# Cheaper PE gate that paces the edge gathers: the held matmul reads the old ring tile as bf16 over a full 128-column weight block

A Trainium2 kernel in Tile, reviewed for correctness before it was run.

## The reference

~~~python
import numpy as np
import jax
import jax.numpy as jnp
def _softmax(x, axis=-1):
    return jax.nn.softmax(x, axis=axis)
def _gelu(x):
    return jax.nn.gelu(x, approximate=True)
def _silu(x):
    return jax.nn.silu(x)
def _sigmoid(x):
    return jax.nn.sigmoid(x)
def _layernorm(x, axis=-1, eps=1e-05):
    m = jnp.mean(x, axis=axis, keepdims=True)
    v = jnp.var(x, axis=axis, keepdims=True)
    return (x - m) / jnp.sqrt(v + eps)
def _scatter_add(tgt, idx, src, axis=0):
    return tgt.at[idx].add(src)
def _segment_sum(src, seg, n):
    return jax.ops.segment_sum(src, seg, n)
kernel_name = 'mk_gnn_preln_d1_gnn_r8_3a1a56'
def setup_inputs(seed: int=0):
    np.random.seed(seed)
    _w = jnp.asarray
    def _rec_inputs():
        import jax
        import jax.numpy as jnp
        _gk = jax.random.key(seed)
        x = -0.0009044 + 1 * jax.random.normal(jax.random.fold_in(_gk, 1), (12500, 32), jnp.float32)
        src = jax.random.randint(jax.random.fold_in(_gk, 2), (400000,), 0, 12500, jnp.int32)
        dst = jax.random.randint(jax.random.fold_in(_gk, 3), (400000,), 0, 12500, jnp.int32)
        _o = jnp.argsort(dst, stable=True)
        src = src[_o]
        dst = dst[_o]
        edge_attr_32 = 0.000196303 + 1.00016 * jax.random.normal(jax.random.fold_in(_gk, 11), (400000, 32), jnp.float32)
        return (x, src, dst, edge_attr_32)
    x, src, dst, edge_attr_32 = _rec_inputs()
    def _L0_gnn_setup():
        import jax, jax.numpy as jnp
        import numpy as np
        N_NODES = 6250
        N_EDGES = 100000
        X_DIM = 32
        E_DIM = 32
        HID = 64
        OUT = 32
        key = jax.random.key(seed)
        ks = jax.random.split(key, 6)
        x = jax.random.normal(ks[0], (N_NODES, X_DIM), dtype=jnp.float32)
        edge_index = jax.random.randint(ks[1], (2, N_EDGES), 0, N_NODES, dtype=jnp.int64)
        edge_attr = jax.random.normal(ks[2], (N_EDGES, E_DIM), dtype=jnp.float32)
        in_dim = 2 * X_DIM + E_DIM
        W1 = jax.random.normal(ks[3], (in_dim, HID), dtype=jnp.float32) * (1.0 / np.sqrt(in_dim))
        b1 = jnp.zeros((HID,), dtype=jnp.float32)
        W2 = jax.random.normal(ks[4], (HID, OUT), dtype=jnp.float32) * (1.0 / np.sqrt(HID))
        b2 = jnp.zeros((OUT,), dtype=jnp.float32)
        return {'x': x, 'edge_index': edge_index, 'edge_attr': edge_attr, 'W1': W1, 'b1': b1, 'W2': W2, 'b2': b2}
    _L0_gnn_all = _L0_gnn_setup()
    _L0_gnn_in = {k: v for k, v in _L0_gnn_all.items() if k in ('W1', 'b1', 'W2', 'b2')}
    del _L0_gnn_all
    return {'x': x, 'src': src, 'dst': dst, 'edge_attr_32': edge_attr_32, 'L0_gnn_W1': _L0_gnn_in['W1'], 'L0_gnn_b1': _L0_gnn_in['b1'], 'L0_gnn_W2': _L0_gnn_in['W2'], 'L0_gnn_b2': _L0_gnn_in['b2']}
def reference(x, src, dst, edge_attr_32, L0_gnn_W1, L0_gnn_b1, L0_gnn_W2, L0_gnn_b2):
    import jax
    import jax.numpy as jnp
    def _L0_gnn_ref(x, edge_index, edge_attr, W1, b1, W2, b2):
        import jax, jax.numpy as jnp
        import numpy as np
        N_NODES = 6250
        N_EDGES = 100000
        X_DIM = 32
        E_DIM = 32
        HID = 64
        OUT = 32
        num_nodes = x.shape[0]
        rol, col = (edge_index[0], edge_index[1])
        e_feat = jnp.concatenate([x[rol], x[col], edge_attr], axis=-1)
        h = jax.nn.relu(e_feat @ W1 + b1)
        v = h @ W2 + b2
        x_cand = jax.ops.segment_max(v, col, num_segments=num_nodes)
        return jnp.maximum(x_cand, x[:, -v.shape[-1]:])
    edge_index = jnp.stack([src, dst])
    h = jnp.maximum(_layernorm(x, axis=-1), 0.0)
    x = x + _L0_gnn_ref(h, edge_index, edge_attr_32, L0_gnn_W1, L0_gnn_b1, L0_gnn_W2, L0_gnn_b2)
    return x
_drawn_inputs = setup_inputs
def setup_inputs(seed=0):
    import zlib
    import numpy as np
    out = dict(_drawn_inputs(seed))
    spreads = {'L0_gnn_b1': (0.0, 0.1), 'L0_gnn_b2': (0.0, 0.1)}
    factors = {}
    for name, (base, spread) in spreads.items():
        noise = np.random.default_rng([zlib.crc32(name.encode()), seed]).standard_normal(out[name].shape)
        drawn = base * np.exp(spread * noise) if base else spread * noise
        out[name] = jnp.asarray(drawn.astype(out[name].dtype))
    for name, factor in factors.items():
        out[name] = (out[name] * factor).astype(out[name].dtype)
    return out
~~~

## The kernel before

This version passed the check below.

~~~python
from contextlib import ExitStack
import concourse.bass as bass
import concourse.tile as tile
from concourse import mybir
from concourse.masks import make_identity
from concourse._compat import with_exitstack
F32 = mybir.dt.float32
F32R = mybir.dt.float32r
F16 = mybir.dt.float16
BF16 = mybir.dt.bfloat16
I32 = mybir.dt.int32
AF = mybir.ActivationFunctionType
ALU = mybir.AluOpType
AX = mybir.AxisListType
DRAM = bass.MemoryType.DRAM
PSUM = bass.MemoryType.PSUM
SP = mybir.EngineType.SP
PE = mybir.EngineType.PE
DVE = mybir.EngineType.DVE
ACT = mybir.EngineType.Activation
POOL = mybir.EngineType.Pool
P = 128
N = 12500
E = 400000
D = 32
HID = 64
NT = 98
NP = P * NT
NS = 4
W = 32
C = 512
J = C // P
K = C // D
NCH = 196
S = NCH * C
SE = E // NS
TS = S // P
EP = NS * S
KEYS = 4
LOAD = 4
A1 = 7
A0 = NT // A1
MM = 4
MMC = range(NCH - 1)
SOME = 3
AHEAD = 4
BLOCK = 14
NB = NCH // BLOCK
FIRST = 16
PIECE = 2 * A0
GP = 3
RING = 24
GATES = (0, 3, 6)
ROUND = 12582912.0
LOW = 1e30
BY_ACT = range(A1 - 2, A1)
ZERO = 392
WEIGHTS = 6 * HID + D + P + 1
EPS = 1e-5
def ap(t, offset, dims):
    return bass.AP(tensor=t.tensor, offset=t.offset + offset, ap=dims)
@with_exitstack
def gnn_kernel(ctx, tc, x, src, src_mm, src_t, dst, dst_ext, lo, lo_c, ends_b, edge_attr, weights, w1, w2, b2, out):
    nc = tc.nc
    const = ctx.enter_context(tc.tile_pool(name="const", bufs=1))
    dram = ctx.enter_context(tc.tile_pool(name="dram", bufs=1, space=DRAM))
    gathered = ctx.enter_context(tc.tile_pool(name="gathered", bufs=RING))
    h_d = dram.tile([NP, D], F32, name="h_d")
    q_d = dram.tile([NP, HID], F32, name="q_d")
    pen_d = dram.tile([EP], BF16, name="pen_d")
    top_d = [dram.tile([NP, D], F32, name=f"top_d{k}") for k in range(2)]
    key_d = dram.tile([len(MMC) * MM * P], F16, name="key_d")
    acc_d = dram.tile([NP, D], F32, name="acc_d")
    v_d = dram.tile([P, D], F32, name="v_d")
    xs = const.tile([P, NT, D], F32, name="xs")
    x_v = x.rearrange("(p t) f -> p t f", p=P)
    h_v = h_d.rearrange("(p t) f -> p t f", p=P)
    pieces = [slice(k, min(k + PIECE, NT)) for k in range(0, NT, PIECE)]
    nc.scalar.dma_start(xs[:, pieces[GP]], x_v[:, pieces[GP]])
    for k in range(GP):
        (nc.sync, nc.scalar)[k % 2].dma_start(xs[:, pieces[k]], x_v[:, pieces[k]])
    src_i = const.tile([P, NCH, K], I32, name="src_i")
    nc.sync.dma_start(src_i.rearrange("p c t -> p (c t)"), src)
    lo_i = const.tile([1, NCH, NS], I32, name="lo_i")
    nc.sync.dma_start(lo_i, lo_c.rearrange("(o c) s -> o c s", o=1))
    ident = const.tile([P, P], F32, name="ident")
    make_identity(nc, ident)
    counts = const.tile([P, W + A1 + A0], F32, name="counts")
    nc.gpsimd.iota(counts[:, :W], pattern=[[1, W]], base=1, channel_multiplier=0,
                   allow_small_or_imprecise_dtypes=True)
    nc.gpsimd.iota(counts[:, W:W + A1], pattern=[[1, A1]], base=0, channel_multiplier=A1,
                   allow_small_or_imprecise_dtypes=True)
    nc.gpsimd.iota(counts[:, W + A1:], pattern=[[1, A0]], base=0, channel_multiplier=0,
                   allow_small_or_imprecise_dtypes=True)
    below = const.tile([P, NCH], F32, name="below")
    for s in range(NS):
        nc.gpsimd.iota(below[s * W:(s + 1) * W], pattern=[[0, NCH]], base=0, channel_multiplier=-1,
                       allow_small_or_imprecise_dtypes=True)
    key_n = const.tile([P, A1], F32, name="key_n")
    nc.gpsimd.iota(key_n, pattern=[[-1, A1]], base=0, channel_multiplier=-A1,
                   allow_small_or_imprecise_dtypes=True)
    hs = const.tile([P, 2, A1, D, A0], F32R, name="hs")
    place_k = const.tile([P, len(MMC) * MM], F32, name="place_k")
    wt = const.tile([P, WEIGHTS], F32, name="wt")
    nc.scalar.dma_start(wt, weights)
    wq = wt[:, 0:4 * HID]
    w1a = wt[:, 4 * HID:5 * HID]
    w1c = wt[:, 5 * HID:6 * HID]
    w2x = wt[:, 6 * HID:6 * HID + D]
    b2r = wt[:, 6 * HID + D:6 * HID + D + P]
    b1c = wt[:, 6 * HID + D + P:WEIGHTS]
    ones = const.tile([P, 1], F32, name="ones")
    nc.gpsimd.memset(ones, 1.0)
    bad = const.tile([P, NB + 1, 2], F32, name="bad")
    nc.gpsimd.memset(bad[:, NB], 0.0)
    general_i = const.tile([1, 1], I32, name="general_i")
    all_parts = []
    gh = {}
    def gather(c, first=0, stop=None):
        n = min(K - MM * (c in MMC), (SE - c * C) // D)
        parts = gh.setdefault(c, [])
        for k in list(range(0, n, SOME))[first:stop]:
            parts.append(gathered.tile([P, SOME, D], F32, name="gh"))
            all_parts.append(parts[-1])
            for i in range(min(SOME, n - k)):
                nc.gpsimd.indirect_dma_start(
                    out=parts[-1][:, i, :], out_offset=None, in_=h_d[:, :],
                    in_offset=bass.IndirectOffsetOnAxis(ap=src_i[:, c, k + i:k + i + 1], axis=0))
    def gather_pair(a, first, stop):
        for x in range(2):
            if a + x < NCH:
                gather(a + x, max(first - J * x, 0), max(stop - J * x, 0) if x == 0 or stop < 2 * J else None)
    def gate(po):
        if len(all_parts) >= RING:
            old = all_parts[len(all_parts) - RING][:, 0, 0:1]
            nc.tensor.matmul(po[0:1, 0:1], old, old, start=True, stop=True)
    early = ctx.enter_context(tc.tile_pool(name="early", bufs=2))
    early_ps = ctx.enter_context(tc.tile_pool(name="early_ps", bufs=1, space=PSUM))
    ctx.enter_context(tc.manual_schedule(engines={SP, PE, DVE, ACT, POOL}))
    consts = early_ps.tile([P, C], F32, name="consts")[:, :W + A1 + A0]
    count_ps, key_ps, place_ps = consts[:, :W], consts[:, W:W + A1], consts[:, W + A1:]
    nc.vector.tensor_copy(consts, counts)
    keys = {}
    hots = {}
    masks = {}
    mm_rows = {}
    hts = {}
    loaded_b, ats = {}, {}
    def group(out, of, last=None):
        nc.vector.tensor_scalar(out, of, 1.0 / A0, 0.5 / A0 - 0.5, op0=ALU.mult, op1=ALU.add)
        nc.vector.tensor_scalar(out, out, ROUND, None, op0=ALU.add)
        nc.vector.tensor_scalar(out if last is None else last, out, ROUND, None, op0=ALU.subtract)
    def places(start, stop):
        se = src_i[:, MMC.start + start:MMC.start + stop, K - MM:]
        pk = place_k.rearrange("p (c m) -> p c m", m=MM)[:, start:stop]
        group(pk, se)
        nc.vector.scalar_tensor_tensor(pk, pk, -float(A0), se, op0=ALU.mult, op1=ALU.add)
    def load_keys(c, queue=nc.scalar):
        if c in MMC and c % KEYS == 0:
            n = min(KEYS, MMC.stop - c)
            kb = early.tile([P, KEYS, MM * P], F16, name="kb", bufs=2)
            queue.dma_start(kb[:, :n], ap(key_d, (c - MMC.start) * MM * P,
                                           [[0, P], [MM * P, n], [1, MM * P]]))
            for k in range(n):
                keys[c + k] = kb[:, k]
    def hot_of(c):
        if c not in hots:
            hots[c] = early.tile([P, A1, MM * P], F32R, name="hot", bufs=2)
        return hots[c]
    def one_hots(c, start, stop):
        if c not in MMC:
            return
        n = stop - start
        nc.vector.tensor_tensor(hot_of(c)[:, start:stop], keys[c][:, None, :].to_broadcast([P, n, MM * P]),
                                key_ps[:, start:stop, None].to_broadcast([P, n, MM * P]), op=ALU.is_equal)
    def one_hots_act(c, groups=BY_ACT):
        if c not in MMC:
            return
        for k in groups:
            away = early.tile([P, MM * P], F32, name="away", bufs=2)
            nc.scalar.activation(away, keys[c], AF.Square, bias=key_n[:, k:k + 1])
            nc.scalar.activation(hot_of(c)[:, k], away, AF.Relu, bias=ones, scale=-1.0)
    def mask_of(c):
        if c in MMC:
            masks[c] = early.tile([P, MM, A0], F32, name="mask", bufs=2)
            nc.vector.tensor_tensor(
                masks[c], place_ps[:, None, :].to_broadcast([P, MM, A0]),
                place_k[:, (c - MMC.start) * MM:(c - MMC.start + 1) * MM, None].to_broadcast([P, MM, A0]),
                op=ALU.is_equal)
    def tile(c, m, held=False):
        if c not in MMC:
            return
        if m == 0:
            mm_rows[c] = early.tile([P, MM, D], F32, name="gm", bufs=6)
        hot = hots[c]
        e = slice(m * P, (m + 1) * P)
        po = early_ps.tile([P, C], F32, name="pv", bufs=3)[:, :D * A0]
        if held:
            gate(po)
        for k in range(A1):
            for part in range(2):
                nc.tensor.matmul(po, hot[:, k, e], hs[:, part, k].rearrange("p f a -> p (f a)"),
                                 start=(k == 0 and part == 0), stop=(k == A1 - 1 and part == 1))
        of_group = po.rearrange("p (f a) -> p f a", a=A0)
        one = early.tile([P, D, A0], F32, name="one", bufs=2)
        nc.vector.tensor_tensor(one, of_group, masks[c][:, m, None, :].to_broadcast([P, D, A0]), op=ALU.mult)
        nc.vector.tensor_reduce(mm_rows[c][:, m, :], one, axis=AX.X, op=ALU.max)
    def to_features(c, part):
        if c >= NCH:
            return
        if c not in hts:
            hts[c] = early.tile([P, K, D], F32, name="ht", bufs=4)
        ht = hts[c]
        n = min(K - MM * (c in MMC), (SE - c * C) // D)
        if part < J:
            r = slice(part * SOME, min((part + 1) * SOME, n))
            if r.start < n:
                nc.vector.transpose(ht[:, r].rearrange("p k e -> p (k e)"),
                                    gh[c][part][:, :r.stop - r.start].rearrange("p k f -> p (k f)"))
        elif c in MMC:
            nc.vector.transpose(ht[:, n:].rearrange("p k e -> p (k e)"),
                                mm_rows.pop(c).rearrange("p k f -> p (k f)"))
        elif n < K:
            nc.vector.memset(ht[:, n:], 0.0)
    def load_block(b, queue=nc.scalar):
        edges = early.tile([P, 2, NS * BLOCK, J], I32, name="di")
        queue.dma_start(edges, dst[:, b])
        ends = early.tile([P, 2, NS * BLOCK], I32, name="ends")
        queue.dma_start(ends, ap(ends_b, b * 2 * NS * BLOCK, [[0, P], [NS * BLOCK, 2], [1, NS * BLOCK]]))
        loaded_b[b] = edges[:, 0], edges[:, 1], ends[:, 0], ends[:, 1]
    def make_block(b):
        di, dn, lo_b, hi_b = loaded_b.pop(b)
        at = ats[b] = early.tile([P, NS * BLOCK, J], F32, name="at")
        step = early.tile([P, NS * BLOCK, J], F32, name="step", bufs=1)
        wide = early.tile([P, NS * BLOCK], F32, name="wide", bufs=1)
        nc.vector.tensor_tensor(at, di, lo_b[:, :, None].to_broadcast([P, NS * BLOCK, J]), op=ALU.subtract)
        nc.vector.tensor_tensor(step, di, dn, op=ALU.is_gt)
        nc.vector.tensor_reduce(bad[:, b, 0:1], step, axis=AX.XY, op=ALU.max)
        nc.vector.tensor_tensor(step, di, dn, op=ALU.not_equal)
        nc.vector.scalar_tensor_tensor(at, at, 1.0, step, op0=ALU.add, op1=ALU.mult)
        nc.vector.tensor_tensor(wide, hi_b, lo_b, op=ALU.subtract)
        nc.vector.tensor_reduce(bad[:, b, 1:2], wide, axis=AX.X, op=ALU.max)
    again = src_i.rearrange("p c t -> p (c t)").bitcast(F32).rearrange("p (t f) -> p t f", f=D)
    with tc.tile_pool(name="nodes", bufs=1) as pool, tc.tile_pool(name="nodes_ps", bufs=2, space=PSUM) as ps:
        sp = pool.tile([P, len(MMC) * MM], I32, name="sp")
        nc.scalar.dma_start(sp, src_mm)
        load_block(0, nc.sync)
        zero = early.tile([P, ZERO], F32, name="zero", bufs=1)
        nc.gpsimd.memset(zero, 0.0)
        h = pool.tile([P, NT, D], F32, name="h")
        sq = pool.tile([P, NT, D], F32, name="sq")
        eps = pool.tile([P, 1], F32, name="eps")
        nc.gpsimd.memset(eps, EPS)
        half = pool.tile([P, pieces[GP].stop - pieces[GP].start, D // 2], F32, name="half")
        lo_w = pool.tile([P, NCH], I32, name="lo_w")
        nc.scalar.dma_start(lo_w, ap(lo, 0, [[NCH, NS], [0, W], [1, NCH]]))
        shares = [(nc.gpsimd if k == GP else nc.vector, pool.tile([P, 2, PIECE], F32, name=f"st{k}"), r)
                  for k, r in enumerate(pieces)]
        def total(v, out, of):
            if v is nc.vector:
                v.tensor_reduce(out, of, axis=AX.X, op=ALU.add)
                return
            k = D // 2
            v.tensor_tensor(half, of[:, :, :k], of[:, :, k:], op=ALU.add)
            while k > 2:
                k //= 2
                v.tensor_tensor(half[:, :, :k], half[:, :, :k], half[:, :, k:2 * k], op=ALU.add)
            v.tensor_tensor(out[:, :, None], half[:, :, 0:1], half[:, :, 1:2], op=ALU.add)
        for k in (0, 1, GP, 2):
            v, st, r = shares[k]
            n = r.stop - r.start
            total(v, st[:, 0, :n], xs[:, r])
            mean = st[:, 0, :n, None].to_broadcast([P, n, D])
            if v is nc.vector:
                v.scalar_tensor_tensor(h[:, r], mean, -1.0 / D, xs[:, r], op0=ALU.mult, op1=ALU.add)
            else:
                v.tensor_scalar(st[:, 0, :n], st[:, 0, :n], 1.0 / D, None, op0=ALU.mult)
                v.tensor_tensor(h[:, r], xs[:, r], mean, op=ALU.subtract)
            nc.scalar.activation(sq[:, r], h[:, r], AF.Square)
        for v, st, r in shares:
            n = r.stop - r.start
            total(v, st[:, 1, :n], sq[:, r])
            nc.scalar.activation(st[:, 0, :n], st[:, 1, :n], AF.Sqrt, scale=1.0 / D, bias=eps)
        for v, st, r in shares:
            n = r.stop - r.start
            nc.vector.reciprocal(st[:, 1, :n], st[:, 0, :n])
            factor = st[:, 1, :n, None].to_broadcast([P, n, D])
            nc.vector.scalar_tensor_tensor(h[:, r], h[:, r], 0.0, factor, op0=ALU.max, op1=ALU.mult)
            nc.sync.dma_start(h_v[:, r], h[:, r])
        for c in range(2):
            gather(c)
        q_v = q_d.rearrange("(p t) o -> p t o", p=P)
        steps = [[(k, min(4, NT - k)) for k in range(t, min(t + 16, NT), 4)] for t in range(0, NT, 16)]
        hts_q = []
        def q_transpose(i):
            fours = steps[i]
            rows = fours[0][1] * D
            hp = ps.tile([P, 4, P], F32, name="hp")
            for j, (k, n) in enumerate(fours):
                nc.tensor.transpose(hp[:n * D, j], h[:, k:k + n].rearrange("p t f -> p (t f)"), ident)
            hts_q.append(pool.tile([P, 4, P], F32, name="hq", bufs=2))
            nc.vector.tensor_copy(hts_q[i][:rows, :len(fours)], hp[:rows, :len(fours)])
        def q_multiply(i):
            fours = steps[i]
            qs = pool.tile([P, 16, HID], F32, name="qs", bufs=4)
            for j in range(0, len(fours), 2):
                two = fours[j:j + 2]
                pp = ps.tile([P, 8, HID], F32, name="pp", bufs=2)
                for m, (k, n) in enumerate(two):
                    nc.tensor.matmul(pp[:, 4 * m:4 * m + n].rearrange("p t o -> p (t o)"), hts_q[i][:n * D, j + m],
                                     wq[:n * D, :n * HID], start=True, stop=True)
                k, n = two[0][0] - fours[0][0], sum(n for _, n in two)
                nc.scalar.activation(qs[:, k:k + n], pp[:, :n], AF.Copy)
            k, n = fours[0][0], sum(n for _, n in fours)
            nc.sync.dma_start(q_v[:, k:k + n], qs[:, :n])
        def parts_of(k):
            r = pieces[k]
            g = slice(r.start // A0, r.stop // A0)
            return [h[:, r].rearrange("p (g a) f -> p g a f", a=A0)] + \
                [hs[:, part, g].rearrange("p g f a -> p g a f") for part in range(2)]
        def split_1(k):
            hr, h1, _ = parts_of(k)
            nc.scalar.activation(h1, hr, AF.Copy)
        def split_2(k):
            hr, h1, h2 = parts_of(k)
            nc.vector.tensor_tensor(h2, hr, h1, op=ALU.subtract)
        for k in range(2):
            split_1(k)
            q_transpose(k)
        key = pool.tile([P, len(MMC) * MM], F32, name="key")
        key16 = pool.tile([P, len(MMC) * MM], F16, name="key16")
        group(key, sp, key16)
        nc.sync.dma_start(key_d.rearrange("(p e) -> p e", p=P), key16)
        load_keys(0, nc.sync)
        de = pool.tile([P, EP // P + 1], I32, name="de")
        nc.sync.dma_start(de, ap(dst_ext, 0, [[EP // P, P], [1, EP // P + 1]]))
        for i in range(len(steps)):
            q_multiply(i)
            if i + 2 < len(steps):
                q_transpose(i + 2)
            if i < len(pieces):
                split_2(i)
                if i + 2 < len(pieces):
                    split_1(i + 2)
        one_hots(0, 0, BY_ACT.start)
        one_hots_act(0)
        places(0, FIRST)
        mask_of(0)
        nc.vector.tensor_tensor(below, below, lo_w, op=ALU.subtract)
        pen = pool.tile([P, EP // P], BF16, name="pen")
        for k in range(0, EP // P, EP // P // 4):
            r = slice(k, k + EP // P // 4)
            nc.vector.tensor_tensor(pen[:, r], de[:, k + 1:k + 1 + EP // P // 4], de[:, r], op=ALU.not_equal)
            nc.scalar.activation(pen[:, r], pen[:, r], AF.Copy, scale=-LOW)
        nc.sync.dma_start(pen_d.rearrange("(p e) -> p e", p=P), pen)
        tile(0, 0)
        to_features(0, 0)
        one_hots_act(1, range(3, A1))
        one_hots(1, 0, 3)
        mask_of(1)
        for m in range(1, MM):
            tile(0, m)
            to_features(0, m)
        to_features(0, J)
    ea_v = edge_attr.rearrange("s f e -> (s f) e")
    with tc.tile_pool(name="edges", bufs=3) as pool, tc.tile_pool(name="edges_ps", bufs=1, space=PSUM) as ps:
        loaded = {}
        windows = {}
        ofs = {}
        bases = {}
        def load(c, queue=nc.scalar):
            if c % LOAD == 0:
                n = min(LOAD, NCH - c) * C
                ea = pool.tile([P, LOAD * C], F32, name="ea", bufs=2)
                nc.sync.dma_start(ea[:, :n], ea_v[:, c * C:c * C + n])
                db = pool.tile([P, LOAD * C], I32, name="db", bufs=2)
                pb = pool.tile([P, LOAD * C], BF16, name="pb", bufs=2)
                queue.dma_start(db[:, :n], ap(dst_ext, 1 + c * C, [[S, NS], [0, D], [1, n]]))
                queue.dma_start(pb[:, :n], ap(pen_d, c * C, [[S, NS], [0, D], [1, n]]))
                for k in range(c, min(c + LOAD, NCH)):
                    loaded[k] = [t[:, (k - c) * C:(k - c + 1) * C] for t in (ea, db, pb)]
            if c % 2 == 0:
                _, base = nc.values_load_multi_w_load_instructions(
                    lo_i[0:1, c:c + 2], engines=[SP], min_val=0, max_val=N,
                    skip_runtime_bounds_check_because="dst is a node, or N where the host pads")
                for k in range(2):
                    bases[c + k] = base[k * NS:(k + 1) * NS]
            qw = pool.tile([P, HID], F32, name="qw", bufs=8)
            for s in range(NS):
                nc.sync.dma_start(qw[s * W:(s + 1) * W, :], q_d[bass.ds(bases[c][s], W), :])
            windows[c] = qw, bases.pop(c)
        def window_hots(c):
            of = ofs[c] = pool.tile([P, C], F32, name="of", bufs=3)
            nc.scalar.activation(of, loaded[c][1], AF.Square, bias=below[:, c:c + 1])
            nc.scalar.activation(of, of, AF.Relu, bias=ones, scale=-1.0)
        def lasts(c):
            last = pool.tile([P, J, NS, W], F32, name="last", bufs=2)
            at = ats[c // BLOCK].rearrange("p (s c) j -> p s c j", s=NS)[:, :, c % BLOCK].rearrange("p s j -> p j s")
            nc.vector.tensor_tensor(last, count_ps[:, None, None, :].to_broadcast([P, J, NS, W]),
                                    at[:, :, :, None].to_broadcast([P, J, NS, W]), op=ALU.is_equal)
            return last
        def leave_1(c, sm):
            px = early_ps.tile([P, C], F32, name="pv", bufs=3).rearrange("p (j q) -> p j q", j=J)
            for j in range(J):
                nc.tensor.transpose(px[:, j, :], sm[:, j * P:(j + 1) * P], ident)
            so = pool.tile([P, J, P], F32, name="so", bufs=2)
            nc.vector.tensor_tensor(so, px, b2r[:, None, :].to_broadcast([P, J, P]), op=ALU.add)
            return so
        def leave_2(c, so, last):
            pw = early_ps.tile([P, C], F32, name="pv", bufs=3)[:, :2 * D]
            for j in range(J):
                for g in range(2):
                    nc.tensor.matmul(pw[g * 2 * W:(g + 1) * 2 * W],
                                     last[:, j, 2 * g:2 * g + 2].rearrange("p s w -> p (s w)"),
                                     so[:, j, g * 2 * D:(g + 1) * 2 * D], start=(j == 0), stop=(j == J - 1))
            wo = pool.tile([P, 2 * D], F32, name="wo")
            nc.scalar.activation(wo, pw, AF.Copy)
            _, base = windows.pop(c)
            for s in range(NS):
                g = slice(s * W, (s + 1) * W)
                nc.sync.dma_start(top_d[s % 2][bass.ds(base[s], W), :], wo[g, s % 2 * D:(s % 2 + 1) * D])
        def into_ph(ph, pairs, start, stop):
            for s in range(NS):
                g = slice(s * D, (s + 1) * D)
                for x, (w, e) in enumerate(pairs):
                    nc.tensor.matmul(ph[s][x * HID:(x + 1) * HID], w[g], e[g], start=start, stop=stop)
        def edges_into(c):
            if c < NCH:
                ph = [ps.tile([P, C], F32, name=f"ph{s}") for s in range(NS)]
                into_ph(ph, [(w1c, loaded[c + x][0]) for x in range(2)], True, False)
                return ph
        def windows_into(c, ph):
            if c < NCH:
                into_ph(ph, [(windows[c + x][0], ofs.pop(c + x)) for x in range(2)], False, False)
        for c in range(AHEAD):
            load(c, nc.sync)
        make_block(0)
        for c in range(2):
            window_hots(c)
        one_hots_act(2)
        for m in range(MM):
            tile(1, m)
            to_features(1, m)
            if m < 2:
                one_hots(2, *((0, 2), (2, BY_ACT.start))[m])
        to_features(1, J)
        for t in top_d:
            nc.scalar.dma_start(ap(t, 0, [[NT * D, P], [ZERO, NT * D // ZERO], [1, ZERO]]),
                                zero[:, None, :].to_broadcast([P, NT * D // ZERO, ZERO]))
        mask_of(2)
        ph = edges_into(0)
        windows_into(0, ph)
        sm = None
        leave = lambda: None
        for c in range(0, NCH, 2):
            a, b = c + 2, c + 3
            gather_pair(a, GATES[0], GATES[1])
            load_keys(a + 2)
            for k in range(c + AHEAD, min(c + AHEAD + 2, NCH)):
                load(k)
            b_next = (c + 3 * AHEAD) // BLOCK
            if c % LOAD and b_next < NB and b_next not in ats and b_next not in loaded_b:
                load_block(b_next)
            tile(a, 0)
            to_features(a, 0)
            ht = [hts.pop(c + x).rearrange("p k e -> p (k e)") for x in range(2)]
            into_ph(ph, [(w1a, ht[x]) for x in range(2)], False, True)
            hid = []
            for s in range(NS):
                hid.append(pool.tile([P, C], F32, name="hid", bufs=6))
                nc.scalar.activation(hid[s], ph[s], AF.Relu, bias=b1c)
            for k in range(a, min(a + 2, NCH)):
                window_hots(k)
            one_hots_act(b)
            one_hots(b, 0, 2)
            tile(a, 1)
            to_features(a, 1)
            one_hots(b, 2, BY_ACT.start)
            mask_of(b)
            tile(a, 2, held=True)
            gather_pair(a, GATES[1], GATES[2])
            to_features(a, 2)
            last = [lasts(c)]
            ph = edges_into(a)
            pv = [early_ps.tile([P, C], F32, name="pv", bufs=3) for x in range(2)]
            for s in range(NS):
                for x in range(2):
                    g = slice(x * HID, (x + 1) * HID)
                    nc.tensor.matmul(pv[x][s * D:(s + 1) * D], w2x[g], hid[s][g], start=True, stop=True)
            windows_into(a, ph)
            leave()
            sms = []
            for x in range(2):
                before = -LOW if sm is None else sm[:, C - 1:C]
                sm = pool.tile([P, C], F32, name="sm", bufs=3)
                nc.vector.tensor_tensor_scan(sm, loaded.pop(c + x)[2], pv[x], before, op0=ALU.add, op1=ALU.max)
                sms.append(sm)
            tile(a, 3)
            one_hots_act(a + 2)
            to_features(a, 3)
            to_features(a, J)
            so = leave_1(c, sms[0])
            last.append(lasts(c + 1))
            tile(b, 0, held=True)
            gather_pair(a, GATES[2], 2 * J)
            if a == NCH - 2:
                nc.gpsimd.tensor_tensor(again.rearrange("p (g a) f -> p g a f", a=A0),
                                        hs[:, 0].rearrange("p g f a -> p g a f"),
                                        hs[:, 1].rearrange("p g f a -> p g a f"), op=ALU.add)
            to_features(b, 0)
            one_hots(a + 2, 0, 2)
            leave_2(c, so, last[0])
            tile(b, 1)
            to_features(b, 1)
            so = leave_1(c + 1, sms[1])
            one_hots(a + 2, 2, BY_ACT.start)
            mask_of(a + 2)
            tile(b, 2)
            to_features(b, 2)
            if c == 2 * AHEAD:
                places(FIRST, len(MMC))
            if (c + 4) % BLOCK == 0 and (c + 4) // BLOCK < NB:
                make_block((c + 4) // BLOCK)
            tile(b, 3, held=True)
            to_features(b, 3)
            to_features(b, J)
            if c == (NB - 1) * BLOCK:
                nc.vector.tensor_scalar(bad[:, :NB, 1], bad[:, :NB, 1], float(W), None, op0=ALU.is_ge)
                nc.vector.tensor_tensor(bad[0:1, NB], lo_i[:, NCH - 1, :2], lo_i[:, 0, 2:], op=ALU.subtract)
                nc.vector.tensor_scalar(bad[0:1, NB], bad[0:1, NB], float(-W), None, op0=ALU.is_gt)
                worst = pool.tile([P, 1], F32, name="worst", bufs=1)
                nc.vector.tensor_reduce(worst, bad, axis=AX.XY, op=ALU.max)
                bp = early_ps.tile([P, C], F32, name="pv", bufs=3)[0:1, 0:1]
                nc.tensor.matmul(bp, worst, ones, start=True, stop=True)
                nc.vector.tensor_copy(general_i, bp)
            leave = lambda c=c + 1, so=so, last=last[1]: leave_2(c, so, last)
        leave()
    with tc.tile_pool(name="out", bufs=1) as pool:
        acc = pool.tile([P, NT, D], F32, name="acc")
        part = pool.tile([P, NT, D], F32, name="part")
        top_v = [t.rearrange("(p t) f -> p t f", p=P) for t in top_d]
        flag = nc.values_load(general_i[0:1, 0:1], min_val=0, max_val=P)
        with tc.If(flag > 0):
            with tc.tile_pool(name="general", bufs=1) as gp, tc.tile_pool(name="general_ps", bufs=1, space=PSUM) as ps:
                acc_v = acc_d.rearrange("(p t) f -> p (t f)", p=P)
                nc.vector.memset(acc, 0.0)
                nc.sync.dma_start(acc_v, acc.rearrange("p t f -> p (t f)"))
                lower = gp.tile([P, P], F32, name="lower")
                nc.gpsimd.iota(lower, pattern=[[-1, P]], base=0, channel_multiplier=1,
                               allow_small_or_imprecise_dtypes=True)
                nc.vector.tensor_scalar(lower, lower, 0.0, None, op0=ALU.is_gt)
                w1f = gp.tile([3 * D, HID], F32, name="w1f")
                nc.sync.dma_start(w1f, w1)
                w2f = gp.tile([HID + 1, D], F32, name="w2f")
                nc.sync.dma_start(w2f[:HID], w2)
                nc.sync.dma_start(w2f[HID:], b2[None, :])
                hid = gp.tile([HID + 1, P], F32, name="hid1")
                nc.vector.memset(hid[HID:], 1.0)
                dst_t = dst_ext[1:1 + EP].rearrange("(s t p) -> s t p", s=NS, p=P)
                ea_t = edge_attr.rearrange("s f (t p) -> s t f p", p=P)
                with tc.For_i(0, TS, 1) as i:
                    for s in range(NS):
                        d_ap = dst_t[s, bass.ds(i, 1), :]
                        dc = gp.tile([P, 1], I32, name="dc")
                        dr = gp.tile([P, P], I32, name="dr")
                        sc = gp.tile([P, 1], I32, name="sc")
                        nc.sync.dma_start(dc, d_ap.rearrange("o p -> p o"))
                        nc.sync.dma_start(dr, d_ap.to_broadcast([P, P]))
                        nc.sync.dma_start(sc, src_t[s, bass.ds(i, 1), :].rearrange("o p -> p o"))
                        xg = gp.tile([P, 2 * D], F32, name="xg")
                        for k, idx in ((0, sc), (1, dc)):
                            nc.gpsimd.indirect_dma_start(
                                out=xg[:, k * D:(k + 1) * D], out_offset=None, in_=h_d[:, :],
                                in_offset=bass.IndirectOffsetOnAxis(ap=idx[:, :1], axis=0))
                        xt = gp.tile([3 * D, P], F32, name="xt")
                        nc.sync.dma_start(xt[2 * D:], ea_t[s, bass.ds(i, 1)].rearrange("o f p -> (o f) p"))
                        pg = ps.tile([2 * D, P], F32, name="pg")
                        nc.tensor.transpose(pg, xg, ident)
                        nc.vector.tensor_copy(xt[:2 * D], pg)
                        p1 = ps.tile([HID, P], F32, name="p1")
                        nc.tensor.matmul(p1, w1f, xt, start=True, stop=True)
                        nc.scalar.activation(hid[:HID], p1, AF.Relu, bias=b1c[:HID])
                        p2 = ps.tile([P, D], F32, name="p2")
                        nc.tensor.matmul(p2, hid, w2f, start=True, stop=True)
                        ve = gp.tile([P, D], F32, name="ve")
                        nc.vector.tensor_copy(ve, p2)
                        nc.sync.dma_start(v_d, ve)
                        sb = gp.tile([P, P, D], F32, name="sb")
                        nc.sync.dma_start(sb, v_d[None, :, :].to_broadcast([P, P, D]))
                        dcf = gp.tile([P, 1], F32, name="dcf")
                        nc.vector.tensor_copy(dcf, dc)
                        eq = gp.tile([P, P], F32, name="eq")
                        nc.vector.tensor_scalar(eq, dr, dcf, None, op0=ALU.is_equal)
                        nc.vector.tensor_tensor(sb, sb, eq[:, :, None].to_broadcast([P, P, D]), op=ALU.mult)
                        top = gp.tile([P, D], F32, name="top")
                        nc.vector.tensor_reduce(top, sb.rearrange("p j f -> p f j"), axis=AX.X, op=ALU.max)
                        nc.vector.tensor_tensor(eq, eq, lower, op=ALU.mult)
                        rep = gp.tile([P, 1], F32, name="rep")
                        nc.vector.tensor_reduce(rep, eq, axis=AX.X, op=ALU.max)
                        nc.vector.scalar_tensor_tensor(rep, rep, float(NP), dcf, op0=ALU.mult, op1=ALU.add)
                        to = gp.tile([P, 1], I32, name="to")
                        nc.vector.tensor_copy(to, rep)
                        old = gp.tile([P, D], F32, name="old")
                        nc.gpsimd.indirect_dma_start(
                            out=old, out_offset=None, in_=acc_d[:, :],
                            in_offset=bass.IndirectOffsetOnAxis(ap=dc[:, :1], axis=0))
                        nc.vector.tensor_tensor(top, top, old, op=ALU.max)
                        nc.gpsimd.indirect_dma_start(
                            out=acc_d[:, :], out_offset=bass.IndirectOffsetOnAxis(ap=to[:, :1], axis=0),
                            in_=top, in_offset=None, bounds_check=NP - 1, oob_is_err=False)
                nc.sync.dma_start(acc.rearrange("p t f -> p (t f)"), acc_v)
                nc.vector.memset(part, 0.0)
                for t, of in zip(top_v, (acc, part)):
                    nc.sync.dma_start(t, of)
        for r in pieces:
            nc.sync.dma_start(acc[:, r], top_v[0][:, r])
            nc.scalar.dma_start(part[:, r], top_v[1][:, r])
        out_v = out.rearrange("(p t) f -> p t f", p=P)
        for r in pieces:
            nc.vector.tensor_tensor(acc[:, r], acc[:, r], part[:, r], op=ALU.max)
            nc.vector.tensor_tensor(acc[:, r], acc[:, r], again[:, r], op=ALU.max)
            nc.vector.tensor_tensor(acc[:, r], acc[:, r], xs[:, r], op=ALU.add)
            nc.sync.dma_start(out_v[:, r], acc[:, r])
def kernel(x, src, dst, edge_attr_32, L0_gnn_W1, L0_gnn_b1, L0_gnn_W2, L0_gnn_b2):
    import numpy as np
    import concourse.bacc as bacc
    from concourse.bass_utils import run_bass_kernel_spmd
    x, src, dst, ea = (np.asarray(a) for a in (x, src, dst, edge_attr_32))
    xp = np.zeros((NP, D), x.dtype)
    xp[:N] = x
    def stripes(a, fill):
        out = np.full((NS, S) + a.shape[1:], fill, a.dtype)
        out[:, :SE] = a.reshape((NS, SE) + a.shape[1:])
        return out
    sp = stripes(src, 0)
    dp = stripes(dst, N)
    dn = np.full((NS, S), N, dst.dtype)
    dn[:, :SE - 1] = dp[:, 1:SE]
    dn[:, SE - 1] = NP
    ep = stripes(ea, 0)
    sc = np.ascontiguousarray(sp.reshape(NS, NCH, K, D).transpose(1, 2, 0, 3).reshape(NCH, K, P))
    sm = sc[MMC.start:MMC.stop, K - MM:]
    w1, w2 = np.asarray(L0_gnn_W1), np.asarray(L0_gnn_W2)
    wt = np.zeros((P, WEIGHTS), w1.dtype)
    for a in range(4):
        g = slice(a * D, (a + 1) * D)
        wt[g, a * HID:(a + 1) * HID] = w1[D:2 * D]
        wt[g, 4 * HID:5 * HID] = w1[:D]
        wt[g, 5 * HID:6 * HID] = w1[2 * D:]
        wt[:, 6 * HID + (1 + a) * D:6 * HID + (2 + a) * D] = np.asarray(L0_gnn_b2)
    for a in range(2):
        g = slice(a * HID, (a + 1) * HID)
        wt[g, 6 * HID:6 * HID + D] = w2
        wt[g, WEIGHTS - 1] = np.asarray(L0_gnn_b1)
    arrays = {
        "x": xp,
        "src": np.ascontiguousarray(sc.transpose(2, 0, 1).reshape(P, NCH * K)),
        "src_mm": np.ascontiguousarray(sm.reshape(P, len(MMC) * MM)),
        "src_t": sp.reshape(NS, TS, P),
        "dst": np.ascontiguousarray(np.stack([a.reshape(NS, NB, BLOCK, J, P) for a in (dp, dn)])
                                    .transpose(5, 2, 0, 1, 3, 4).reshape(P, NB, 2, NS * BLOCK, J)),
        "dst_ext": np.concatenate([np.full(1, N, dst.dtype), dp.reshape(-1)]),
        "lo": np.ascontiguousarray(dp[:, ::C]),
        "lo_c": np.ascontiguousarray(dp[:, ::C].T),
        "ends": np.ascontiguousarray(np.stack([dp[:, ::C], dp[:, np.minimum(np.arange(C, S + 1, C), SE) - 1]])
                                     .reshape(2, NS, NB, BLOCK).transpose(2, 0, 1, 3)),
        "edge_attr": np.ascontiguousarray(ep.transpose(0, 2, 1)),
        "weights": wt,
        "w1": np.ascontiguousarray(L0_gnn_W1),
        "w2": np.ascontiguousarray(L0_gnn_W2),
        "b2": np.ascontiguousarray(L0_gnn_b2),
    }
    nc = bacc.Bacc("TRN2", target_bir_lowering=False, num_devices=1)
    args = [
        nc.dram_tensor(f"in_{name}", a.shape, mybir.dt.from_np(a.dtype), kind="ExternalInput").ap()
        for name, a in arrays.items()
    ]
    args.append(nc.dram_tensor("out_0", (NP, D), F32, kind="ExternalOutput").ap())
    with tile.TileContext(nc) as tc:
        gnn_kernel(tc, *args)
    r = run_bass_kernel_spmd(nc, [{f"in_{name}": a for name, a in arrays.items()}], core_ids=[0])
    return r.results[0]["out_0"][:N]
~~~

## The change

The gathers run ahead through a ring of 24 tiles, and a dummy matmul in `gate` ties the release of the oldest ring tile to a chosen point in the TensorE stream. The change replaces the one-column fp32 matmul with a bf16 view of the same tile: 128 columns as stationary operand and one column as moving operand. A bf16 weight block of full width loads by the fast path and avoids the slower fp32 matmul. The result is scratch, because the first real matmul of the tile starts with `start=True` on the same bank.

~~~diff
--- before.py
+++ after.py
@@ -131,10 +131,10 @@
             if a + x < NCH:
                 gather(a + x, max(first - J * x, 0), max(stop - J * x, 0) if x == 0 or stop < 2 * J else None)
     def gate(po):
         if len(all_parts) >= RING:
-            old = all_parts[len(all_parts) - RING][:, 0, 0:1]
-            nc.tensor.matmul(po[0:1, 0:1], old, old, start=True, stop=True)
+            old = all_parts[len(all_parts) - RING].rearrange("p k f -> p (k f)").bitcast(BF16)[:, :P]
+            nc.tensor.matmul(po[:, 0:1], old, old[:, 0:1], start=True, stop=True)
     early = ctx.enter_context(tc.tile_pool(name="early", bufs=2))
     early_ps = ctx.enter_context(tc.tile_pool(name="early_ps", bufs=1, space=PSUM))
     ctx.enter_context(tc.manual_schedule(engines={SP, PE, DVE, ACT, POOL}))
     consts = early_ps.tile([P, C], F32, name="consts")[:, :W + A1 + A0]
~~~

## The check

The check is the build for the chip, then a run in the instruction-level simulator with its race detector on. The run must end, and the outputs must be finite and agree with the reference within bounds. The ways it can end:

A. it passes
B. a data race: two accesses to the same memory (SBUF, PSUM or DRAM) that nothing orders, a PSUM bank conflict among them
C. a semaphore race: a wait that different increments can meet, or an increment or clear that is not ordered with a wait and can change what the wait sees
D. deadlock or hang: instructions wait on each other for ever, whether the build finds the cycle, the simulator stops, or the run times out
E. NaN or inf turns up in an output or on the way
F. wrong values: finite, but they differ from the reference by more than the check allows
G. a read of memory that was never written or still holds another tile's data, or an access out of bounds
H. the build refuses the kernel: no space, an operand or instruction that the hardware rules do not allow, or a check of the builder such as low-precision accumulation
I. the chip stops the program with an error

## The review, before the run

**Which tile the gate reads.** `all_parts[len(all_parts) - RING]` is the tile 24 parts before the next one gathered, and its release depends on all its accessors, this PE read among them, so it is still owned when PE reads it. After the two prologue gathers there are 8 parts, 16 after c=0 and 24 after c=2. The first real gate is therefore at c=2, in `tile(b, 3, held=True)`, on `all_parts[0]`. The gate then runs several times per pair. Safe, as before.

**Unwritten bytes.** The old gate read one fp32 of row 0. The new one reads 128 bf16, which is 64 fp32, or rows 0 and 1 of the `[P, 3, 32]` tile. Chunks in `MMC` have n = 12, so all their parts hold three rows. The last chunk has n = (100000 - 195*512)//32 = 5, giving parts of 3 and 2 rows. Rows 0 and 1 are always written.

**Ordering.** The PE read now depends on the DMAs of rows 0 and 1, which Tile tracks on the tile's bytes. The next gather into the slot waits for the PE read. The old tile belongs to a pair gathered 24 parts earlier, so no new cycle arises.

**PSUM.** `po[:, 0:1]` lies in the bank of the `pv` tile that the gate is first to write. The following matmul has `start=(k == 0 and part == 0)` and writes all 448 columns on 128 partitions. The Trainium skill's PSUM page says such a matmul clears the written bits and overwrites. Scratch in column 0 therefore should not reach `one` or `mm_rows`. Both writers are PE, in order.

**Shapes and dtypes.** `[P, 96]` fp32 becomes `[P, 192]` bf16, cut to `[:, :P]`. The stationary operand is 128x128, the moving operand 128x1 and the output 128x1 in fp32. Both operands are bf16 and start aligned. The remaining build doubt is whether `bitcast` accepts a change of element size; elsewhere in the kernel it only goes I32 to F32.

**Numerics of the view: the place that deserves the least trust.** `bitcast(BF16)` does not convert. Each fp32 of `h` becomes two bf16 numbers. The odd columns are the high halves, sensible values near h. The even columns are the low 16 mantissa bits read as sign, exponent and mantissa. These bits are close to uniform, since `h` is the product of a normalised difference and a reciprocal.

An exponent field of 255 occurs in about 1 of 256 such halves, and that is inf or NaN. ReLU zeroes about half of the entries. The 128 x 64 low halves of one gate thus hold about 4096 random patterns, of which about 16 are inf or NaN.

The product is worse. The moving column `old[:, 0:1]` is itself a low half. For an even output row, each nonzero product has two random exponents, so about one in eight exceeds fp32 range. With about 32 nonzero pairs over K = 128, nearly every such output is inf or NaN. A NaN in the moving column spoils all 128 outputs.

The old gate multiplied real fp32 activations and stayed finite. Elsewhere the kernel avoids non-finite numbers, with `LOW = 1e30` in place of infinity and `memset(ht[:, n:], 0.0)` for the tail.

The final output would probably still be right, because column 0 is overwritten before any read. A simulator that checks operands or results of each instruction for finiteness would stop at the first gate. If only the outputs are checked, the version passes. A view limited to the high halves, or the former fp32 operand, would remove the question.

Chances: A 26%, B 2%, C 1%, D 2%, E 59%, F 2%, G 2%, H 5%, I 1%.

Forecast: E

## The result

The version produced NaN or inf.

~~~text
NonfiniteError: the PE array's copy of I-1466's weights has 19 nan elements, 0.115966796875%
~~~

## The repair

A later version passed the same check. Against the failing version:

~~~diff
--- before.py
+++ after.py
@@ -132,8 +132,9 @@
                 gather(a + x, max(first - J * x, 0), max(stop - J * x, 0) if x == 0 or stop < 2 * J else None)
     def gate(po):
         if len(all_parts) >= RING:
-            old = all_parts[len(all_parts) - RING].rearrange("p k f -> p (k f)").bitcast(BF16)[:, :P]
-            nc.tensor.matmul(po[:, 0:1], old, old[:, 0:1], start=True, stop=True)
+            old = all_parts[len(all_parts) - RING].rearrange("p k f -> p (k f)").bitcast(BF16)
+            old = old.rearrange("p (k two) -> p k two", two=2)[:, :, 1]
+            nc.tensor.matmul(po[:SOME * D, 0:1], old, old[:, 0:1], start=True, stop=True)
     early = ctx.enter_context(tc.tile_pool(name="early", bufs=2))
     early_ps = ctx.enter_context(tc.tile_pool(name="early_ps", bufs=1, space=PSUM))
     ctx.enter_context(tc.manual_schedule(engines={SP, PE, DVE, ACT, POOL}))
~~~

## Why

The fault is in `gate`: `old = all_parts[len(all_parts) - RING].rearrange("p k f -> p (k f)").bitcast(BF16)[:, :P]`. The bitcast converts nothing. It presents each fp32 of the gathered tile as two 16-bit words and calls each one a bf16 number.

The word at odd position holds the sign, the exponent and the top seven mantissa bits. It is the fp32 value truncated, so it is finite whenever the fp32 value is finite. The word at even position holds the low 16 mantissa bits. Read as bf16, those bits become a sign, an 8-bit exponent and a 7-bit mantissa, though they carry no such meaning.

The tool's percentage gives the size of the operand. 19 / 0.00115966796875 = 16384 = 128 x 128, which is the size of the full weight block `old` of the new matmul. Other weight blocks, such as `hot[:, k, e]`, have that size too, but they are unchanged from the version that passed. Half of it, 8192 elements, are low halves. `h` is built with `0.0, factor, op0=ALU.max, op1=ALU.mult`, so about half of its entries are exactly zero and their low halves are zero too. That leaves about 4096 nearly uniform patterns. An exponent field of 255 occurs in 1 of 256, and 127 of 128 of those have a nonzero mantissa. About 16 NaNs are expected, with a spread of about 4, and 19 fits.

Order of events: each of `gather(0)` and `gather(1)` makes 4 parts. The trips c=0 and c=2 add 8 each, in steps of 3, 3 and 2. `len(all_parts)` reaches 24 only before `tile(b, 3, held=True)` of c=2, so the first gate is there and reads `all_parts[0]`. A weight block free of NaNs is very unlikely, so the run should stop at that first gate. The message names I-1466 without a trip, so this is an inference. It speaks of the array's copy of the weights, so the check fired on the loaded operand, before any product mattered.

The earlier `gate` read `[:, 0, 0:1]` as fp32, a real activation, and passed.

In the repair, the line that cures the fault is `old.rearrange("p (k two) -> p k two", two=2)[:, :, 1]`. It keeps only the odd words, all finite because the fp32 values are. The moving operand `old[:, 0:1]` is then a high half as well. Layer-normalised values of 32 features are small, so products and sums stay finite. This removes the bad operands and does not merely quiet the check.

Dropping `[:, :P]` leaves 192 words, of which 96 are taken. `po[:SOME * D, 0:1]` only matches the output to those 96 weight columns and has no part in the NaN. The wider read now includes row 2 of each part. Only the last part of chunk 195 lacks that row. `tile` returns before the gate when its chunk is not in `MMC`, so the last gate is in `tile(a, 2, held=True)` with a=194. By then 194 * 4 + 3 = 779 parts exist, so the largest gated index is 755, in chunk 188, whose rows are all written.

The evidence does not settle whether the block also held infinities or whether the product would also have been flagged. Nor does it show what the gate now costs: by the rule on the Trainium skill's tensor engine page, 96 columns no longer meet the 128-weight condition for fast weight load.

## On a chip

Probably no harm to the output: the gate's result sits in column 0 of `po`, and the real matmul that follows with `start=True` overwrites it, as the Trainium skill's PSUM page describes for `first_mm`. Nothing shown says that the chip objects to NaN weights, and no chip run is shown.

## The review in hindsight

The review was right, and the step that decided it was the section on the numerics of the view. It said "`bitcast(BF16)` does not convert", identified the even columns as low mantissa bits, and estimated that "about 16 are inf or NaN". The tool counted 19 NaNs in the weights.

It also saw that the final output was no protection, because the check can stop at an operand, and it placed the first gate correctly at c=2. Its suggestion of "a view limited to the high halves" is the repair that passed. The arithmetic on overflowing products is sound, but the run stopped before it could be tested. No real flaw shows in the deciding step.

## What to carry to other kernels

When a tile is bitcast to a narrower float, ask what each narrow word contains. The low half of an fp32 read as bf16 is an arbitrary bit pattern, and about 1 in 256 random patterns is NaN or inf. A dummy matmul whose result is discarded still has its weights checked for finiteness in this simulator. If a bf16 view of fp32 data is needed, take the high halves, which are finite whenever the source is, and recheck that every element of the wider view has been written.
